# A change to a kernel

A Trainium2 kernel in raw Bass. Each change is traced through the code before it is run; then its result is given, and at the end why.

## The inputs

The reference program's inputs, by name, type and shape:

~~~text
x: float32 [4, 256, 256]
itok_BxS_13_99985: int32 [4, 256]
ctx_2048: float32 [4, 256, 256]
itok_BxS_0_1023: int32 [4, 256]
mask_BxSx4224_bf0: bool [4, 256, 528]
L0_ffn_gate_w: float32 [256, 768]
L0_ffn_up_w: float32 [256, 768]
L0_ffn_down_w: float32 [768, 256]
L0_ffn_gate_scale: float32 [768]
L0_ffn_up_scale: float32 [768]
L0_ffn_down_scale: float32 [256]
L1_ffn_w1: float32 [704, 256]
L1_ffn_w2: float32 [256, 704]
L1_ffn_w3: float32 [704, 256]
L2_xattn_wq: float32 [256, 256]
L2_xattn_wk: float32 [256, 256]
L2_xattn_wv: float32 [256, 256]
L2_xattn_wo: float32 [256, 256]
L2_ffn_gate_w: float32 [1024, 256]
L2_ffn_gate_b: float32 [1024]
L2_ffn_val_w: float32 [1024, 256]
L2_ffn_val_b: float32 [1024]
L2_ffn_out_w: float32 [256, 1024]
L2_ffn_out_b: float32 [256]
L3_xattn_W_kvc: float32 [256, 64]
L3_xattn_W_dq: float32 [256, 96]
L3_xattn_W_uq: float32 [96, 2048]
L3_xattn_W_qr: float32 [96, 1024]
L3_xattn_W_uk: float32 [64, 2048]
L3_xattn_W_kr: float32 [64, 64]
L3_xattn_W_uv: float32 [64, 2048]
L3_xattn_W_o: float32 [2048, 256]
L3_ffn_gate_w: float32 [256, 64]
L3_ffn_gate_proj_w: float32 [64, 256, 96]
L3_ffn_up_proj_w: float32 [64, 256, 96]
L3_ffn_down_proj_w: float32 [64, 96, 256]
~~~

## The kernel

This version passes the check below. Parts that the changes do not touch are left out, as marked.

~~~python
from contextlib import ExitStack
import numpy as np
import concourse.bass as bass
from concourse import mybir
F32 = mybir.dt.float32
F32R = mybir.dt.float32r
BF16 = mybir.dt.bfloat16
F16 = mybir.dt.float16
FP8 = mybir.dt.float8e4
I32 = mybir.dt.int32
U32 = mybir.dt.uint32
ALU = mybir.AluOpType
ACT = mybir.ActivationFunctionType
AX = mybir.AxisListType
P = 128
NT = 8
D = 256
EPS = 1e-5
MAGIC = 12582912.0
HALF = 1536.0
MAGIC_HALF = MAGIC + 0x6600
FAR = -float(2.0 ** 100)
# ... lines 23 to 29 stand in the diff
SC6 = float(np.float32(1.0) / np.sqrt(np.float32(192)))
WN = (("w1", 1408, 704 * 256), ("w3", 1408, 704 * 256), ("w2", 1536, 704 * 256), ("g2", 2048, 1 << 18),
      ("v2", 2048, 1 << 18), ("o2", 2048, 1 << 18))
class Count:
    def __init__(self, sem, base):
        self.sem, self.base = sem, base
    def at(self, n):
        return self.sem, self.base + n
class Signals:
    def __init__(self, nc, ctx):
        self.nc, self.ctx = nc, ctx
        self.sems, self.value = {}, {}
# ... lines 42 to 50 left out
class Room:
    def __init__(self, nc, at):
        self.nc, self.at = nc, at
    def __call__(self, name, shape, dt=F32):
# ... lines 55 to 57 left out
        n *= {F32: 4, F32R: 4, I32: 4, U32: 4, BF16: 2, FP8: 1}[dt]
        t = self.nc.alloc_sbuf_tensor_at(name, shape, dt, offset=self.at)
        self.at += (n + 31) // 32 * 32
        assert self.at <= self.nc.sbuf_usable_end
        return t
# ... lines 63 to 69 stand in the diff
    m.buf_out = nc.dram_tensor("rows_out", [NONE, D], F32, kind="Internal").ap()
    m.buf_bias = nc.dram_tensor("bias_parts", [3, 2048], BF16, kind="Internal").ap()
    a = Room(nc, (nc.sbuf_base + 31) // 32 * 32)
    m.X = a("X", [P, NT, D])
    hn = a.at
    m.HN = a("HN", [P, NT, D])
    m.ident, m.ones, m.before = [a(n, [P, P]) for n in ("ident", "ones", "before")]
    m.identb = a("identb", [P, P], BF16)
# ... lines 78 to 84 stand in the diff
    m.ids, m.seg = a("ids", [P, NT], I32), a("seg", [P, NT], I32)
    m.ge, m.em = a("ge", [P, 3, NT]), a("em", [P, 4, NT])
# ... lines 87 to 90 left out
    m.gw, m.rw = a("gw", [P, 6]), a("rw", [P, 6])
# ... lines 92 to 169 left out
    a.at = al.at
# ... lines 171 to 174 left out
    m.iota = a("iota", [P, 256])
    a = Room(nc, max(a.at, rest + 129312))
    seventh = a.at
    m.cosa = a("cosa", [P, 2, 256])
    m.sint = a("sint", [P, 256])
    top = a.at
# ... lines 181 to 203 left out
        both(m.w7f, m.w7l, a, e)
    assert a.at <= after_turned + 16384
# ... lines 206 to 219 stand in the diff
    assert a.at <= rest
    a = Room(nc, sixth)
    m.w7h.append(a("w7h3", [P, 640], F32R))
# ... lines 223 to 229 stand in the diff
        both(m.w7f, m.w7l, a, FIRST + e)
    m.sg7 = [a(f"sg7{i}", [96, 512]) for i in range(3)]
# ... lines 232 to 243 stand in the diff
    a = Room(nc, rest + NW * 5120 + 18 * 2048)
    m.rw7 += [a(f"rw7{i}", [P, 8, D]) for i in range(6, NT)]
    assert a.at <= seventh
def ffn_memory(a, ax, ag, al, tag, hid, bias):
# ... lines 248 to 256 left out
    if bias:
# ... lines 258 to 261 left out
    T.matmul(out, lh, rh, start=first, stop=False, **kw)
    T.matmul(out, lh, rl, start=False, stop=False, **kw)
    return T.matmul(out, ll, rh, start=False, stop=last, **kw)
# ... lines 265 to 275 stand in the diff
        V, m = self.nc.vector, self.m
        V.wait_ge(*x)
        V.bn_stats(m.st[:, t, :], m.X[:, t, :]).then_inc(self.bn.sem, 1)
        V.wait_ge(*self.bn.at(t + 1))
        V.bn_aggr(m.mv[:, t, :], m.st[:, t, :]).then_inc(self.mv.sem, 1)
    def vector_var(self, g):
        V, m = self.nc.vector, self.m
        p = slice(2 * g, 2 * g + 2)
        V.wait_ge(*self.mv.at(2 * g + 2))
        V.tensor_scalar(m.ve[:, p], m.mv[:, p, 1], EPS, self.width, ALU.add, ALU.mult).then_inc(self.var.sem, 1)
    def gpsimd_rstd(self, g):
        G, m = self.nc.gpsimd, self.m
        p = slice(2 * g, 2 * g + 2)
        G.wait_ge(*self.var.at(g + 1))
        G.tensor_tensor(m.rs[:, p], m.ve[:, p], m.neghalf[:], ALU.pow).then_inc(self.rstd.sem, 1)
    def vector_apply(self, g):
        V, m = self.nc.vector, self.m
        V.wait_ge(*self.rstd.at(g + 1))
# ... lines 294 to 299 stand in the diff
        if g >= 2:
            T.wait_ge(*self.htl.at(g - 1))
        for c in range(2):
            for j in range(2):
                i = T.transpose(m.B[g % 2][:, c * 256 + j * 128:c * 256 + j * 128 + 128],
                                m.HN[:, 2 * g + j, c * 128:c * 128 + 128], m.ident[:])
        i.then_inc(self.tr.sem, 1)
    def scalar_high(self, g):
        A, m = self.nc.scalar, self.m
# ... lines 309 to 312 left out
        V, m = self.nc.vector, self.m
# ... lines 314 to 342 left out
def begin(nc, io, m, sig):
# ... lines 344 to 349 left out
    def sync():
        S = nc.sync
        for g in range(4):
            S.dma_start(m.X[:, 2 * g:2 * g + 2, :], io["x"][:, 2 * g:2 * g + 2, :]).then_inc(m.ld_x[g].sem, 16)
# ... lines 354 to 363 left out
        for e in range(FIRST, LAST, 8):
            n = min(8, LAST - e)
            S.dma_start(m.buf_in[e * CAP:(e + n) * CAP, :].rearrange("(p r) n -> p r n", r=2 * n),
                        m.zt[0:96, :].unsqueeze(1).to_broadcast([96, 2 * n, ROW])).then_inc(m.zeroed.sem, 16)
    def gpsimd():
        G, c = nc.gpsimd, m.const
        G.memset(m.ident[:], 0.0).then_inc(c.sem, 1)
        G.wait_ge(*c.at(1))
        G.affine_select(out=m.ident[:], in_=m.ident[:], compare_op=ALU.not_equal, fill=1.0, base=0,
# ... lines 373 to 380 stand in the diff
        G.affine_select(out=m.before[:], in_=m.ones[:], compare_op=ALU.is_ge, fill=0.0, base=-1,
                        pattern=[[1, P]], channel_multiplier=-1).then_inc(c.sem, 1)
        G.tensor_copy(m.identb[:], m.ident[:]).then_inc(c.sem, 1)
        G.wait_ge(*c.at(10))
    return {"sync": sync, "gpsimd": gpsimd}
def l0x(nc, io, m, sig):
    T, V, A, G, B = nc.tensor, nc.vector, nc.scalar, nc.gpsimd, m.B
    norm = m.norm = Norm(nc, m, sig)
    x = m.x = sig("x", 32)
    done = m.xfinal = lambda t: x.at(16 * (t // 4) + 12 + t % 4 + 1)
    nxt = m.next_norm = Norm(nc, m, sig)
# ... lines 392 to 521 left out
def l0f(nc, io, m, sig):
    T, V, A, G, S, B = nc.tensor, nc.vector, nc.scalar, nc.gpsimd, nc.sync, m.B
# ... lines 524 to 528 left out
    nxt = m.next_norm = Norm(nc, m, sig, False, width=32.0)
# ... lines 530 to 561 left out
        for bank, wt in ((bg, gwv), (bu, uwv)):
# ... lines 563 to 593 left out
    def scalar():
        A.wait_ge(*m.ld_scale.at(48))
        A.wait_ge(*m.ld_ctx.at(16))
        for k in range(12):
            A.wait_ge(*up.at(k + 1))
            A.activation(m.sg0[k % 2][:], B[2 + 2 * (k % 2)][:], ACT.Silu,
                         scale=m.gs[:, k % 6:k % 6 + 1]).then_inc(gate.sem, 1)
# ... lines 601 to 662 left out
def l1x(nc, io, m, sig):
    T, V, A, G, S, B = nc.tensor, nc.vector, nc.scalar, nc.gpsimd, nc.sync, m.B
# ... lines 665 to 667 left out
    nxt = m.next_norm = Norm(nc, m, sig, False)
    hsh, hsl = sig("normed_hi", NT), sig("normed_lo", NT)
    sc, nm, ex, tr = [sig(n, 32) for n in ("scores", "neg_max", "exps", "probs_T")]
# ... lines 671 to 688 left out
        S.dma_start(m.iota[:], io["iota"].partition_broadcast(P)).then_inc(m.tabld.sem, 16)
# ... lines 690 to 795 left out
    def scalar():
        ffn = m.ahead[704]
        for k in range(20):
# ... lines 799 to 816 left out
            for i in heads:
                n = 2 * (k % 3) + i % 2
                A.wait_ge(*nm.at(2 * k + i % 2 + 1))
                for mc in range(2):
                    a = A.activation(m.p2[n][:, mc, :], B[2 * (k % 2) + i % 2][:, mc * 256:mc * 256 + 256], ACT.Exp,
                                     bias=m.nm2[n][:, mc:mc + 1], accum_out=m.su2[t % 2][:, mc, i:i + 1])
# ... lines 823 to 830 left out
    def vector():
        ffn = m.ahead[704]
        for k in range(20):
# ... lines 834 to 846 left out
            if k >= 5 and k % 2:
# ... lines 848 to 851 left out
                V.tensor_tensor(m.at2[t % 2][:], B[6][:, 0:256], m.rb2[t % 2][:], ALU.mult).then_inc(att.sem, 1)
# ... lines 853 to 870 left out
    def gpsimd_bias():
# ... lines 872 to 874 left out
        for i in range(2):
            G.tensor_scalar(m.bc[0][:, i, :], m.bc[0][:, i, :], m.rw[:, 3 + i:4 + i], 1.0, ALU.mult,
                            ALU.mult).then_inc(bsplit.sem, 1)
# ... lines 878 to 884 left out
    def gpsimd():
        for k in range(20):
# ... lines 887 to 895 left out
            if k >= 5 and k % 2:
                t = k // 2 - 2
                G.wait_ge(*att.at(t + 1))
                G.tensor_tensor(m.X[:, t, :], m.at2[t % 2][:], m.X[:, t, :], ALU.add).then_inc(x.sem, 1)
# ... lines 900 to 907 left out
def bitffn(nc, io, m, sig, f, hid, names, kidx, missing, bias, beside):
    T, V, A, G, S, B = nc.tensor, nc.vector, nc.scalar, nc.gpsimd, nc.sync, m.B
    nh, nk = hid // 2, (hid + 127) // 128
# ... lines 911 to 917 stand in the diff
    mx, mc, rc, dg, du = [sig(n, 4) for n in ("x_max", "x_clip", "x_recip", "x_gate_scale", "x_up_scale")]
    xq, xt, xqt, dm = [sig(n, NT) for n in ("x_quant", "x_quant_T", "x_quant_T_sbuf", "down")]
    hmx, hmc, hrc, dh, hq, ht, hqt = [sig(n, NT) for n in (
        "h_max", "h_clip", "h_recip", "h_scale", "h_quant", "h_quant_T", "h_quant_T_sbuf")]
    up, gate, hd = [sig(n, 2 * NT) for n in ("up", "gate", "hid_p" if bias else "hid")]
    if bias:
# ... lines 924 to 946 left out
    def tensor_turn_x(t):
# ... lines 948 to 958 left out
        xl = low_half(f.xf[t % 3][:], D)
        for c in range(2):
            i = T.transpose(pb[:, c * 128:c * 128 + 128], xl[:, c * 128:c * 128 + 128], m.identb[:])
        i.then_inc(xt.sem, 1)
# ... lines 963 to 1003 left out
    def scalar_turned_x(t):
        A.wait_ge(*xt.at(t + 1))
        A.activation(f.xqt[t % 2][:].rearrange("p c n -> p (c n)"), B[0][:].bitcast(F16)[:, 0:256], ACT.Copy,
                     bias=-HALF).then_inc(xqt.sem, 1)
        if bias:
            A.copy(f.xr[t % 2][0:9, :], B[0][:].bitcast(BF16)[0:9, 256:384]).then_inc(xr.sem, 1)
    def scalar_turned_h(t):
# ... lines 1011 to 1013 left out
        a = A.activation(f.hqt[t % 2][:, 0:full, :].rearrange("p c n -> p (c n)"), pb[:, 0:full * 128], ACT.Copy,
                         bias=-HALF)
# ... lines 1016 to 1018 left out
    def scalar_round_x(t):
# ... lines 1020 to 1022 left out
        A.activation(f.xf[t % 3][:], m.HN[:, t, :], ACT.Copy, scale=f.rc[:, t:t + 1],
                     bias=MAGIC_HALF).then_inc(xq.sem, 1)
    def scalar_round_h(t):
        A.wait_ge(*hrc.at(t + 1))
        A.activation(f.h[t % 3][:], f.h[t % 3][:], ACT.Copy, scale=f.hrc[:, t:t + 1],
                     bias=MAGIC_HALF).then_inc(hq.sem, 1)
# ... lines 1029 to 1044 left out
    def vector_max_h(t):
        w = slice(t, t + 1)
        V.wait_ge(*hd.at(2 * t + 2))
        V.tensor_reduce(f.hmx[:, w], f.h[t % 3][:], AX.X, ALU.max, apply_absolute_value=True).then_inc(hmx.sem, 1)
        V.wait_ge(*hmx.at(t + 1))
        V.tensor_scalar(f.hmc[:, w], f.hmx[:, w], EPS, 1.0 / 127.0, ALU.max, ALU.mult).then_inc(hmc.sem, 1)
        V.wait_ge(*hmc.at(t + 1))
        V.reciprocal(f.hrc[:, w], f.hmc[:, w]).then_inc(hrc.sem, 1)
    def vector_up(t):
# ... lines 1054 to 1057 left out
        for c2 in range(2):
            w = slice(c2 * nh, c2 * nh + nh)
            V.wait_ge(*gate.at(2 * t + c2 + 1))
            V.scalar_tensor_tensor(f.h[t % 3][:, w], B[3 + 2 * c2][:, 0:nh], f.du[:, t:t + 1], f.sg[c2][:], ALU.mult,
                                   ALU.mult).then_inc(hd.sem, 1)
    def vector_max_x(t):
        w, p = slice(t, t + 2), t // 2
        V.wait_ge(*norm.hn.at(t + 2))
        V.tensor_reduce(f.mx[:, w], m.HN[:, w, :], AX.X, ALU.max, apply_absolute_value=True).then_inc(mx.sem, 1)
        V.wait_ge(*mx.at(p + 1))
        V.tensor_scalar(f.mc[:, w], f.mx[:, w], EPS, 1.0 / 127.0, ALU.max, ALU.mult).then_inc(mc.sem, 1)
        V.wait_ge(*mc.at(p + 1))
        V.reciprocal(f.rc[:, w], f.mc[:, w]).then_inc(rc.sem, 1)
    def vector_add(t):
# ... lines 1072 to 1075 left out
        V.scalar_tensor_tensor(m.X[:, t, :], B[7][:, 0:D], f.dh[:, t:t + 1], m.X[:, t, :], ALU.mult,
                               ALU.add).then_inc(x.sem, 1)
    def vector():
# ... lines 1079 to 1082 left out
        for k in range(3, NT + 5):
# ... lines 1084 to 1087 left out
            if k == 4:
                norm.vector_apply(3)
# ... lines 1090 to 1092 left out
                nxt.vector_stats(k - 6, done(k - 6))
            if k in (7, 9, 11):
# ... lines 1095 to 1102 stand in the diff
                vector_add(k - 5)
    def gpsimd_scales(t):
# ... lines 1105 to 1108 left out
        G.tensor_scalar(f.dg[:, w], f.mc[:, w], m.gw[:, kidx[0]:kidx[0] + 1], 1.0, ALU.mult, ALU.mult).then_inc(dg.sem, 1)
        G.tensor_scalar(f.du[:, w], f.mc[:, w], m.gw[:, kidx[1]:kidx[1] + 1], 1.0, ALU.mult, ALU.mult).then_inc(du.sem, 1)
        if bias:
            G.wait_ge(*rc.at(p + 1))
            for i, r in enumerate((f.rc, f.r1, f.r2)):
                G.tensor_copy(f.r9[:, w, 3 * i:3 * i + 3], r[:, w].unsqueeze(2).to_broadcast([P, 2, 3])).then_inc(
# ... lines 1115 to 1120 left out
    def gpsimd_scale_h(t):
        w = slice(t, t + 1)
        G.wait_ge(*hmc.at(t + 1))
        G.tensor_scalar(f.dh[:, w], f.hmc[:, w], m.gw[:, kidx[2]:kidx[2] + 1], 1.0, ALU.mult, ALU.mult).then_inc(dh.sem, 1)
    def gpsimd_bias(t):
        G.tensor_tensor(m.X[:, t, :], m.X[:, t, :], m.bb[:], ALU.add).then_inc(xb.sem, 1)
    def gpsimd():
        norm.gpsimd_rstd(3)
        if bias:
            G.wait_ge(*m.biasld.at(48))
        for k in range(3, NT + 5):
# ... lines 1132 to 1134 left out
                gpsimd_scale_h(k - 3)
            if bias and k < NT + 3:
# ... lines 1137 to 1142 stand in the diff
    ahead.vector_max_x, ahead.gpsimd_scales = vector_max_x, gpsimd_scales
    parts = {"tensor": tensor, "scalar": scalar, "vector": vector, "gpsimd": gpsimd}
    if bias:
        parts["sync"] = sync
    return parts
def l2x(nc, io, m, sig):
    T, V, A, G, S, B = nc.tensor, nc.vector, nc.scalar, nc.gpsimd, nc.sync, m.B
    norm, prev = m.next_norm, m.xfinal
    x = m.x = sig("x", NT)
    done = m.xfinal = lambda t: x.at(t + 1)
    nxt = m.next_norm = Norm(nc, m, sig, False)
    pj, pjh, pjl = sig("qkv", 12), sig("qkv_hi", 12), sig("qkv_lo", 12)
    sc, nm, bi, ex, ri, tr = [sig(n, NT) for n in ("scores", "neg_max", "exp_bias", "exps", "recip", "probs_T")]
# ... lines 1156 to 1350 left out
    A, G = nc.scalar, nc.gpsimd
# ... lines 1352 to 1364 left out
def keys(nc, io, m, sig):
    T, V, A, G, S, B = nc.tensor, nc.vector, nc.scalar, nc.gpsimd, nc.sync, m.B
# ... lines 1367 to 1369 left out
    rope, turned, added, roph = [sig(n, c) for n, c in (
        ("rope_keys", 4), ("rope_turned", 4), ("rope_added", 2), ("rope_hi", 4))]
    m.keys_done = sig("keys", 4)
    unit, rows, m.rows_done = sig("ident_fp32r", 1), sig("value_rows", 1), sig("value_rows_sbuf", 1)
# ... lines 1374 to 1424 left out
    def scalar(k):
# ... lines 1426 to 1428 left out
        if 11 <= k < 13:
            for t in range(4 * k - 44, 4 * k - 40):
                A.activation(m.nm6[:, t, :], m.iota[:], ACT.Square,
                             bias=m.segf[:, t:t + 1]).then_inc(square.sem, 1)
# ... lines 1433 to 1480 left out
    T, V, A, G, B = nc.tensor, nc.vector, nc.scalar, nc.gpsimd, m.B
# ... lines 1482 to 1576 left out
def l3x(nc, io, m, sig):
    T, V, A, G, B = nc.tensor, nc.vector, nc.scalar, nc.gpsimd, m.B
# ... lines 1579 to 1581 left out
    m.next_norm = Norm(nc, m, sig, rows=m.row7[:, :, 0:D])
# ... lines 1583 to 1587 left out
    sc, mn, ex, ri, tr, pt = [sig(n, 64) for n in ("scores", "masked", "exps", "recip", "probs_T", "probs_T_sbuf")]
# ... lines 1589 to 1596 left out
        S = nc.sync
# ... lines 1598 to 1604 left out
    def tensor_query(k):
# ... lines 1606 to 1613 left out
        if k >= 14:
            g, ago = routing(2 * k - 1)
# ... lines 1616 to 1675 left out
    def tensor():
        for k in range(74):
# ... lines 1678 to 1687 left out
            if k >= 26:
                g, ago = routing(k)
# ... lines 1690 to 1697 left out
    def scalar():
        for k in range(74):
# ... lines 1700 to 1705 left out
            if 3 <= k < 67:
                k2 = k - 3
                A.wait_ge(*mn.at(k2 + 1))
                for s in range(2):
                    a = A.activation(m.p6[k2 % 5][:, s, :], m.sc6[k2 % 3][:, s, :], ACT.Exp,
                                     bias=m.mn6[k2 % 5][:, s:s + 1], scale=-1.0,
# ... lines 1712 to 1721 left out
            if k >= 26:
                g, ago = routing(k)
# ... lines 1724 to 1731 left out
    def vector():
        V.wait_ge(*m.window.at(1))
        for k in range(74):
            if k >= 26:
                g, ago = routing(k)
# ... lines 1737 to 1745 left out
            if 4 <= k < 68:
                j = (k - 4) % 5
                V.wait_ge(*ex.at(k - 3))
                V.reciprocal(m.ri6[j][:], m.su6[j][:]).then_inc(ri.sem, 1)
# ... lines 1750 to 1759 left out
            if k < 64 and k % 2 == 0:
                q, j = k // 2, k // 2 % 2
                V.wait_ge(*qp.at(q + 1))
                V.tensor_tensor(m.qs[j][:], B[1][:, 0:256], m.sint[:], ALU.mult).then_inc(qs.sem, 1)
                V.tensor_tensor(m.qf[j][:], B[0][:].rearrange("p (s n) -> p s n", s=2), m.cosa[:],
                                ALU.mult).then_inc(qf.sem, 1)
# ... lines 1766 to 1774 left out
            if k >= 26:
                g, ago = routing(k)
                if ago == 1:
# ... lines 1778 to 1786 stand in the diff
            if k >= 10 and k % 2 and (k - 10) // 2 % 8 == 7:
                g = (k - 10) // 16
                V.wait_ge(*y.at(8 * g + 8))
                for q in range(2):
                    t = 2 * g + q
                    V.tensor_tensor(m.X[:, t, :], B[7][:, q * 256:q * 256 + 256], m.X[:, t, :],
                                    ALU.add).then_inc(x.sem, 1)
    def gpsimd():
        r.gpsimd_small()
        for k in range(74):
            if 4 <= k < 68:
                j = (k - 4) % 5
                G.wait_ge(*ri.at(k - 3))
                for s in range(2):
                    i = G.tensor_scalar(m.p6[j][:, s, :], m.p6[j][:, s, :], m.ri6[j][:, s:s + 1], 1.0, ALU.mult,
                                        ALU.mult)
# ... lines 1803 to 1816 stand in the diff
        self.nc, self.io, self.m = nc, io, m
        self.ld = [sig(f"load{s}", 16 * (E7 // 8)) for s in range(8)]
        self.hi = sig("w7_hi", E7)
        self.lo_v, self.lo_g = sig("w7_lo_v", E7 - FIRST), sig("w7_lo_g", FIRST)
    def slot(self, e):
        return e if e < FIRST else FIRST + (e - FIRST) % NW
# ... lines 1823 to 1831 left out
        S, m = self.nc.sync, self.m
# ... lines 1833 to 1836 left out
        A, m = self.nc.scalar, self.m
# ... lines 1838 to 1840 left out
        V = self.nc.vector
# ... lines 1842 to 1845 left out
        G = self.nc.gpsimd
# ... lines 1847 to 1849 left out
class Router:
    def __init__(self, nc, io, m, sig):
        self.nc, self.io, self.m = nc, io, m
        self.norm = m.next_norm
        self.rld, self.bld = sig("load10", 16), sig("load11", 16)
        self.small, self.ht32, self.lg, self.lo, self.m8, self.mr, self.mk = [sig(n, c) for n, c in (
            ("ones_bf16", 2), ("normed_T_f32", 4), ("logits", 4), ("logits_sbuf", 4), ("top8", 8), ("replaced", 8),
            ("chosen", 4))]
        self.cnt, self.sl, self.s8, self.si = [sig(n, c) for n, c in (
# ... lines 1859 to 1866 stand in the diff
        S.dma_start(m.base7[:], self.io["base"]).then_inc(self.bld.sem, 16)
    def gpsimd_small(self):
# ... lines 1869 to 1874 stand in the diff
        self.norm.vector_var(g)
    def tensor_turn(self, g, bank):
        T, m = self.nc.tensor, self.m
        T.wait_ge(*self.norm.hn.at(2 * g + 2))
        for c in range(2):
            for j in range(2):
                i = T.transpose(bank[:, c * 256 + j * 128:c * 256 + j * 128 + 128],
                                m.row7[:, 2 * g + j, c * 128:c * 128 + 128], m.ident[:])
        i.then_inc(self.norm.tr.sem, 1)
    def scalar_turned(self, g, bank):
        A, m = self.nc.scalar, self.m
# ... lines 1886 to 1889 left out
        A, m = self.nc.scalar, self.m
# ... lines 1891 to 1894 left out
        V, m = self.nc.vector, self.m
# ... lines 1896 to 1900 left out
        T, m = self.nc.tensor, self.m
# ... lines 1902 to 1910 left out
    def vector_mask(self, g, bank):
        V, m, p = self.nc.vector, self.m, slice(2 * g, 2 * g + 2)
        V.wait_ge(*self.lg.at(g + 1))
        V.tensor_copy(m.lo7[:, p, :], bank[:, 0:128].rearrange("p (m n) -> p m n", m=2)).then_inc(self.lo.sem, 1)
        V.wait_ge(*self.lo.at(g + 1))
        for t in (2 * g, 2 * g + 1):
# ... lines 1917 to 1933 stand in the diff
            T.wait_ge(*self.bld.at(16))
            T.wait_ge(*self.small.at(2))
        T.wait_ge(*self.mk.at(g + 1))
        T.matmul(bank[:, 0:128], m.ones[0:1, :], m.base7[0:1, :], start=True, stop=False)
        for t in (2 * g, 2 * g + 1):
            o = bank[:, t % 2 * 64:t % 2 * 64 + 64]
            for q in range(t):
                T.matmul(o, m.oneb[:], m.mk7[:, q * 64:q * 64 + 64], start=False, stop=False)
# ... lines 1942 to 1944 left out
        T, m = self.nc.tensor, self.m
# ... lines 1946 to 1950 left out
    def vector_slots(self, g, bank):
        V, m, p = self.nc.vector, self.m, slice(2 * g, 2 * g + 2)
        V.wait_ge(*self.cnt.at(g + 1))
        V.tensor_tensor(m.sl7[:, p, :].rearrange("p m n -> p (m n)"), bank[:, 0:128],
                        m.mk7[:, 128 * g:128 * g + 128], ALU.mult).then_inc(self.sl.sem, 1)
        V.wait_ge(*self.sl.at(g + 1))
        for t in (2 * g, 2 * g + 1):
            V.max(m.s87[:, t, :], m.sl7[:, t, :]).then_inc(self.s8.sem, 1)
        V.wait_ge(*self.s8.at(2 * g + 2))
        V.tensor_scalar(m.si7[:, p, :], m.s87[:, p, :], -1.0, None, ALU.add).then_inc(self.si.sem, 1)
    def gpsimd_scatter(self, g, i):
        G, m = self.nc.gpsimd, self.m
# ... lines 1963 to 1990 stand in the diff
        V, m = self.nc.vector, self.m
        V.wait_ge(*self.total.at(1))
        V.reduce_max(m.top7[:], bank[0:1, 0:64], AX.X).then_inc(self.top.sem, 1)
        V.wait_ge(*self.top.at(1))
        V.tensor_scalar(m.fit7[:], m.top7[:], float(CAP), None, ALU.is_le).then_inc(m.fit.sem, 1)
class Dense:
    def __init__(self, nc, m, sig, runs, others=0):
        self.nc, self.m = nc, m
        self.up, self.gate, self.hid, self.hidh, self.hidl = [sig(n, runs + others) for n in (
            "up", "gate", "hid", "hid_hi", "hid_lo")]
        self.down = sig("down", 2 * runs + others)
# ... lines 2002 to 2005 left out
    def tensor_up(self, i, e, n, part, at=None):
        T, m = self.nc.tensor, self.m
# ... lines 2008 to 2018 left out
        A, m, n = self.nc.scalar, self.m, i % 2
# ... lines 2020 to 2023 left out
    def vector(self, i, at):
        V, m, n = self.nc.vector, self.m, i % 2
        V.wait_ge(*self.gate.at(at + 1))
        V.tensor_tensor(m.h7[n][:], m.B[self.up_banks(i)[1]][0:96, :], m.sg7[n][:], ALU.mult).then_inc(self.hid.sem, 1)
# ... lines 2028 to 2030 left out
        T, m, n = self.nc.tensor, self.m, i % 2
# ... lines 2032 to 2042 left out
        V, m = self.nc.vector, self.m
# ... lines 2044 to 2051 left out
def head(nc, io, m, sig):
    T, V, A, G, S, B = nc.tensor, nc.vector, nc.scalar, nc.gpsimd, nc.sync, m.B
# ... lines 2054 to 2103 left out
    def vector():
        r.vector_stats(3, prev)
        r.norm.vector_apply(3)
        for i in range(nd + 1):
# ... lines 2108 to 2111 left out
            if i == 0:
                r.vector_mask(3, bank)
# ... lines 2114 to 2122 stand in the diff
                dense.vector_add(q, e, n, 2 * q, x, lambda t: 4 * (q - 1) + t % 4 + 1 if e else 0)
            if i >= 3:
                w7.vector_low(FIRST + i - 3)
        for e in range(FIRST + nd - 2, FIRST + 8):
# ... lines 2127 to 2133 stand in the diff
    return {"tensor": tensor, "scalar": scalar, "vector": vector, "gpsimd": gpsimd, "sync": sync}
def few(nc, io, m, sig):
# ... lines 2136 to 2146 stand in the diff
    n_v, n_t = NT - len(by_tensor), len(by_tensor)
    red, x, out = sig("rows_sum", 3 * n_v), sig("x", 4 * nl + n_v), sig("st_out", 16 * NT)
# ... lines 2149 to 2153 left out
    def rows(buf, e):
        return buf[e * CAP:e * CAP + CAP, :].rearrange("(p r) n -> p r n", r=2)
    def part(s):
        n = s % 6
        return n // 2, slice(n % 2 * 256, n % 2 * 256 + CAP)
    def sync():
# ... lines 2160 to 2169 stand in the diff
                w7.sync_load(e)
        for y in range(NY):
            S.wait_ge(*ysc[y].at(32 * -(-(ns - y) // NY)))
# ... lines 2173 to 2175 left out
        for t in range(NT):
            S.wait_ge(*(xs.at(rank(t) + 1) if t in by_tensor else x.at(4 * nl + rank(t) + 1)))
# ... lines 2178 to 2190 stand in the diff
        wh, wl = w7.high(e), w7.low(e)
        T.wait_ge(*w7.low_done(e))
        T.wait_ge(*xl.at(s + 1))
# ... lines 2194 to 2201 left out
    def tensor_down(s):
# ... lines 2203 to 2206 left out
        if s >= 2:
            T.wait_ge(*ye.at(s - 1))
# ... lines 2209 to 2234 left out
    def tensor_sum(t):
# ... lines 2236 to 2241 left out
        T.matmul(B[6][:, 0:D], m.ident[:], m.X[:, t, :], start=False, stop=True).then_inc(summed.sem, 1)
    def scalar_gate(s):
        n, w = part(s)
        A.wait_ge(*up.at(s + 1))
        A.activation(m.sg7[s % 3][:, 0:CAP], B[2 + s % 2][0:96, 0:CAP], ACT.Silu).then_inc(gate.sem, 1)
    def scalar_turn(s):
        A.wait_ge(*xt.at(s + 1))
# ... lines 2249 to 2260 stand in the diff
        A.wait_ge(*hid.at(s + 1))
        A.copy(m.h7h[n][:, w], m.h7[n][:, w]).then_inc(hidh.sem, 1)
    def scalar():
        for k in range(ns + 11):
            if 7 <= k < ns + 7:
                scalar_gate(k - 7)
            if 4 <= k < ns + 4:
# ... lines 2268 to 2277 left out
        for t in by_tensor:
            A.wait_ge(*summed.at(rank(t) + 1))
            A.copy(m.X[:, t, :], B[6][:, 0:D]).then_inc(xs.sem, 1)
    def vector_turn(s):
        V.wait_ge(*xh.at(s + 1))
        V.tensor_tensor(m.x7l[s % 3][:], B[s % 2][:, 0:2 * CAP].rearrange("p (c n) -> p c n", c=2),
                        m.x7h[s % 3][:].bitcast(F32), ALU.subtract).then_inc(xl.sem, 1)
    def vector_low(s):
# ... lines 2286 to 2296 stand in the diff
        V.tensor_tensor(m.h7[n][:, w], B[2 + s % 2][0:96, CAP:2 * CAP], m.sg7[s % 3][:, 0:CAP],
                        ALU.mult).then_inc(hid.sem, 1)
    def vector_sum(t):
        r, n = m.rw7[t], 3 * rank(t)
        V.wait_ge(*rld[t].at(16))
        V.tensor_tensor(r[:, 0:4, :], r[:, 0:4, :], r[:, 4:8, :], ALU.add).then_inc(red.sem, 1)
        V.wait_ge(*red.at(n + 1))
        V.tensor_tensor(r[:, 0:2, :], r[:, 0:2, :], r[:, 2:4, :], ALU.add).then_inc(red.sem, 1)
        V.wait_ge(*red.at(n + 2))
        V.tensor_tensor(r[:, 0, :], r[:, 0, :], r[:, 1, :], ALU.add).then_inc(red.sem, 1)
    def vector():
        V.wait_ge(*prev.at(8 * FIRST))
        for k in range(ns + 9):
            if 5 <= k < ns + 5:
# ... lines 2311 to 2318 stand in the diff
            if 7 <= k < ns + 7:
                vector_gated(k - 7)
        for k in range(nl + 1):
            if k < nl:
                dense.vector(k, ns + k)
# ... lines 2324 to 2326 left out
        for t in range(NT):
# ... lines 2328 to 2332 left out
            V.tensor_tensor(m.X[:, t, :], m.X[:, t, :], m.rw7[t][:, 0, :], ALU.add).then_inc(x.sem, 1)
# ... lines 2334 to 2339 stand in the diff
                    out=m.buf_out, out_offset=bass.IndirectOffsetOnAxis(ap=m.di7[:, s, r:r + 1], axis=0),
                    in_=m.ye7[s % NY][:, r, :], in_offset=None, bounds_check=NONE - 1,
                    oob_is_err=False).then_inc(ysc[s % NY].sem, 16)
    return {"tensor": tensor, "scalar": scalar, "vector": vector, "gpsimd": gpsimd, "sync": sync}
def every(nc, io, m, sig):
    T, V, A, G, S = nc.tensor, nc.vector, nc.scalar, nc.gpsimd, nc.sync
# ... lines 2346 to 2349 left out
    def sync():
        for e in range(FIRST + NW, E7):
            S.wait_ge(*dense.down.at(4 * (e - NW - FIRST) + 4))
            w7.sync_load(e)
        S.wait_ge(*m.scattered.at(16 * 64))
        for t in range(NT):
            S.wait_ge(*x.at(4 * (runs - 2 + t // 4) + t % 4 + 1))
            S.dma_start(io["out"][:, t, :], m.X[:, t, :]).then_inc(out.sem, 16)
# ... lines 2358 to 2388 left out
    m, sig = Mem(), Signals(nc, ctx)
# ... lines 2390 to 2407 left out
    sig.value = {name: value.get(name, 0) for name in sig.sems}
# ... lines 2409 to 2422 left out
def layouts(i):
    a = {k: np.asarray(v) for k, v in i.items()}
    def rows(m, n=None):
        k = m.shape[0] // P
        return m.reshape(k, P, m.shape[1]).transpose(1, 0, 2).reshape(P, k * m.shape[1])
# ... lines 2428 to 2463 left out
    z["base"] = np.tile(np.arange(E7, dtype=np.float32) * CAP + 1, 2)[None]
# ... lines 2465 to 2467 left out
def kernel(**inputs):
# ... lines 2469 to 2472 left out
    for name, v in layouts(inputs).items():
        arrays[f"in_{name}"] = v
        io[name] = nc.dram_tensor(f"in_{name}", v.shape, mybir.dt.from_np(v.dtype), kind="ExternalInput").ap()
    io["out"] = nc.dram_tensor("out_0", (P, NT, D), F32, kind="ExternalOutput").ap()
# ... lines 2477 to 2480 left out
~~~

## The check

Each version is built for the chip and then run in the instruction-level simulator with its race detector on. The run must end, and the outputs must be finite and agree with the reference within bounds. A version can fail by a data race, a semaphore race, a deadlock, NaN or inf, wrong values, a read of memory that it has not written, or a refusal by the build. The simulator fills memory that was never written with NaN and refuses most reads of bytes that still belong to an earlier tile.

## Change 1, to the kernel above

~~~diff
--- before.py
+++ after.py
@@ -23,7 +23,8 @@
 E7 = 64
 CAP = 192
 FIRST, LAST = 4, 62
-ROW = D + 2 * E7
+ROW = 288
+S8, W8, BASE = D, D + 8, D + 16
 NONE = 8 * 1024
 RSC = float(1.0 / np.sqrt(np.float32(32)))
 SC4 = 1.0 / 16.0
@@ -63,7 +64,7 @@
 def both(whole, low, a, e):
     whole.append(Room(a.nc, a.at)(f"w7f{e}", [P, 640]))
     low.append(a(f"w7l{e}", [P, 640], F32R))
-NW, NX, NY = 12, 8, 4
+NW, NX, LOADS, NY = 12, 12, 8, 4
 def memory(nc, ctx, m):
     m.B = [ctx.enter_context(nc.psum_tensor(f"bank{i}", [P, 512], F32)) for i in range(8)]
     m.buf_in = nc.dram_tensor("slots_in", [E7 * CAP + 1024, ROW], F32, kind="Internal").ap()
@@ -78,7 +79,7 @@
     m.neghalf = a("neghalf", [P, 2])
     m.st = a("st", [P, NT, 6])
     m.mv = a("mv", [P, NT, 2])
-    m.ve, m.rs, m.idf, m.segf = [a(n, [P, NT]) for n in ("ve", "rs", "idf", "segf")]
+    m.ve, m.rs, m.sh, m.idf, m.segf = [a(n, [P, NT]) for n in ("ve", "rs", "sh", "idf", "segf")]
     m.zt = a("zt", [P, ROW])
     m.place = a("place", [P, NT])
     m.placei = a("placei", [P, NT], I32)
@@ -206,14 +207,16 @@
     a = Room(nc, ternary)
     m.hT32 = Room(nc, hn)("hT32", [P, 2, 1024])
     m.row7 = a("row7", [P, NT, ROW])
-    m.wt7 = m.row7[:, :, D:D + E7]
+    m.wt7 = a("wt7", [P, NT, E7])
     m.rg = a("rg", [P, 2, 64])
     m.base7 = a("base7", [1, 128])
     m.lo7 = a("lo7", [P, NT, 64])
     m.mk7 = a("mk7", [P, NT * 64], BF16)
     m.oneb, m.beforeb = a("oneb", [P, P], BF16), a("beforeb", [P, P], BF16)
     m.sl7 = a("sl7", [P, NT, 64])
-    m.m87, m.s87 = [a(n, [P, NT, 8]) for n in ("m87", "s87")]
+    m.m87, m.s87 = a("m87", [P, NT, 8]), m.row7[:, :, S8:W8]
+    m.my7i, m.my7 = [a(n, [96, LAST - FIRST, 2], dt) for n, dt in (("my7i", I32), ("my7", F32))]
+    m.rank7i, m.rank7 = [a(n, [96, 8], dt) for n, dt in (("rank7i", I32), ("rank7", F32))]
     m.si7 = a("si7", [P, NT, 8], U32)
     m.ng7, m.sm7, m.r7 = [a(n, [P, NT]) for n in ("ng7", "sm7", "r7")]
     m.top7, m.fit7 = a("top7", [1, 1]), a("fit7", [1, 1], I32)
@@ -223,7 +226,8 @@
     both(m.w7f, m.w7l, a, 3)
     assert a.at <= seventh
     a = Room(nc, top)
-    m.ex7, m.mr7 = a("ex7", [P, NT, 64]), a("mr7", [P, NT, 64])
+    m.ex7, m.mr7 = a("ex7", [P, 4, 64]), a("mr7", [P, 4, 64])
+    m.eq7 = [a(f"eq7{i}", [P, 8, E7]) for i in range(2)]
     a = Room(nc, rest)
     for e in range(NW):
         m.w7h.append(a(f"w7h{FIRST + e}", [P, 640], F32R))
@@ -232,12 +236,14 @@
     m.h7 = [a(f"h7{i}", [96, 512]) for i in range(3)]
     m.h7h, m.h7l = [[a(f"h7{n}{i}", [96, 512], F32R) for i in range(3)] for n in "hl"]
     assert a.at == rest + NW * 5120 + 12 * 2048
-    m.xe7 = [a(f"xe7{i}", [96, 2, ROW]) for i in range(NX)]
+    m.xe7 = a("xe7", [96, NX, 2, ROW])
     m.x7h, m.x7l = [[a(f"x7{n}{i}", [P, 2, CAP], F32R) for i in range(3)] for n in "hl"]
     m.ye7 = [a(f"ye7{i}", [96, 2, D]) for i in range(NY)]
-    m.wv7 = a("wv7", [96, LAST - FIRST, 2])
+    m.wd7 = a("wd7", [96, 2, LAST - FIRST, 2])
+    m.own7 = [a(f"own7{i}", [96, 8, 8]) for i in range(2)]
+    m.pick7 = [a(f"pick7{i}", [96, 2, 8, 8]) for i in range(2)]
     m.di7 = a("di7", [96, LAST - FIRST, 2], U32)
-    assert a.at <= seventh
+    assert a.at <= top + 4096
     a = Room(nc, rest)
     m.rw7 = [a(f"rw7{i}", [P, 8, D]) for i in range(6)]
     assert a.at <= rest + 10 * 5120
@@ -265,11 +271,11 @@
 def low_half(a, n):
     return a.bitcast(BF16).rearrange("p (n two) -> p n two", two=2)[:, 0:n, 0]
 class Norm:
-    def __init__(self, nc, m, sig, turned=True, rows=None, width=1.0):
+    def __init__(self, nc, m, sig, turned=True, rows=None, width=1.0, shifted=0):
         self.nc, self.m, self.width = nc, m, width
         self.rows = m.HN if rows is None else rows
         self.bn, self.mv, self.hn = sig("bn", NT), sig("meanvar", NT), sig("normed", NT)
-        self.var, self.rstd = sig("var", 4), sig("rstd", 4)
+        self.var, self.rstd, self.shift = sig("var", 4), sig("rstd", 4), sig("shift", shifted)
         if turned:
             self.tr, self.hth, self.htl = sig("normed_T", 4), sig("normed_T_hi", 4), sig("normed_T_lo", 4)
     def vector_stats(self, t, x):
@@ -294,6 +300,16 @@
         for t in (2 * g, 2 * g + 1):
             V.tensor_scalar(self.rows[:, t, :], m.X[:, t, :], m.mv[:, t, 0:1], m.rs[:, t:t + 1],
                             ALU.subtract, ALU.mult).then_inc(self.hn.sem, 1)
+    def gpsimd_apply(self, g):
+        G, m = self.nc.gpsimd, self.m
+        for t in (2 * g, 2 * g + 1):
+            G.wait_ge(*self.rstd.at(g + 1))
+            G.tensor_scalar(m.sh[:, t:t + 1], m.mv[:, t, 0:1], m.rs[:, t:t + 1], -1.0, ALU.mult,
+                            ALU.mult).then_inc(self.shift.sem, 1)
+        for t in (2 * g, 2 * g + 1):
+            G.wait_ge(*self.shift.at(t + 1))
+            G.tensor_scalar(self.rows[:, t, :], m.X[:, t, :], m.rs[:, t:t + 1], m.sh[:, t:t + 1], ALU.mult,
+                            ALU.add).then_inc(self.hn.sem, 1)
     def tensor_turn(self, g):
         T, m = self.nc.tensor, self.m
         T.wait_ge(*self.hn.at(2 * g + 2))
@@ -373,8 +389,8 @@
                         pattern=[[-1, P]], channel_multiplier=1).then_inc(c.sem, 1)
         G.memset(m.neghalf[:], -0.5).then_inc(c.sem, 1)
         G.memset(m.ones[:], 1.0).then_inc(c.sem, 1)
-        G.memset(m.zt[:, 0:D + E7], 0.0).then_inc(c.sem, 1)
-        G.memset(m.zt[:, D + E7:ROW], float(NONE)).then_inc(c.sem, 1)
+        G.memset(m.zt[:, 0:BASE], 0.0).then_inc(c.sem, 1)
+        G.memset(m.zt[:, BASE:ROW], float(NONE)).then_inc(c.sem, 1)
         G.iota(m.placei[:], pattern=[[1024, NT]], base=-1, channel_multiplier=8).then_inc(c.sem, 1)
         G.wait_ge(*c.at(7))
         G.tensor_copy(m.place[:], m.placei[:]).then_inc(c.sem, 1)
@@ -911,7 +927,7 @@
     norm, prev = m.next_norm, m.xfinal
     x = m.x_of[hid] = sig("x", NT)
     done = m.xfinal = lambda t: x.at(t + 1)
-    nxt = m.next_norm = Norm(nc, m, sig)
+    nxt = m.next_norm = Norm(nc, m, sig, shifted=6)
     wg = m.QW[names[0]][:].rearrange("p (c m) -> p c m", c=2)
     wu = m.QW[names[1]][:].rearrange("p (c m) -> p c m", c=2)
     wd = m.QW[names[2]][:].rearrange("p (c m) -> p c m", m=D)
@@ -1095,8 +1111,6 @@
                 nxt.vector_var((k - 7) // 2)
             if k in (10, 12):
                 nxt.vector_low((k - 10) // 2)
-            if k in (8, 10, 12):
-                nxt.vector_apply((k - 8) // 2)
             if k < NT + 2:
                 vector_up(k - 2)
             if k >= 5:
@@ -1137,6 +1151,7 @@
                 gpsimd_bias(k - 3)
             if k in (7, 9, 11):
                 nxt.gpsimd_rstd((k - 7) // 2)
+                nxt.gpsimd_apply((k - 7) // 2)
             beside["gpsimd"](k)
     ahead.tensor_turn_x, ahead.tensor_up = tensor_turn_x, tensor_up
     ahead.scalar_round_x, ahead.scalar_turned_x, ahead.scalar_gate = scalar_round_x, scalar_turned_x, scalar_gate
@@ -1778,9 +1793,11 @@
                     r.vector_stats(g, done)
                 if ago == 2:
                     r.norm.vector_apply(g)
-                if ago == 8:
-                    r.vector_places(g)
-                if ago == 9:
+                if ago in (9, 11):
+                    r.vector_own(2 * g + (ago - 9) // 2)
+                if ago in (10, 12):
+                    r.vector_row_weights(2 * g + (ago - 10) // 2)
+                if ago == 14:
                     r.vector_weights(g)
                 if ago == 13:
                     r.vector_low(g)
@@ -1803,14 +1820,16 @@
                 i.then_inc(pn.sem, 1)
             if k in (13, 17, 21, 25):
                 w7.gpsimd_low(k // 4 - 3)
+            if k == 24:
+                r.gpsimd_places()
             if k >= 26:
                 g, ago = routing(k)
                 if ago == 1:
                     r.norm.gpsimd_rstd(g)
-                if ago >= 10:
-                    r.gpsimd_scatter(g, ago - 10)
+                if ago >= 11:
+                    r.gpsimd_scatter(g, ago - 11)
                 elif g:
-                    r.gpsimd_scatter(g - 1, ago + 6)
+                    r.gpsimd_scatter(g - 1, ago + 5)
     return {"tensor": tensor, "scalar": scalar, "vector": vector, "gpsimd": gpsimd, "sync": sync}
 class Weights:
     def __init__(self, nc, io, m, sig):
@@ -1859,8 +1878,9 @@
             ("counts", 4), ("slots", 4), ("slots8", 8), ("slot_ids", 4))]
         self.total, self.top, m.fit = sig("totals", 1), sig("largest", 1), sig("fit", 1)
         m.scattered = sig("scattered", 16 * 64)
-        self.ng, self.ex, self.wt = sig("neg_top", 4), sig("exps_router", 8), sig("router_weights", 20)
-        self.places = sig("places", 8)
+        self.ng, self.ex, self.wt = sig("neg_top", 4), sig("exps_router", 8), sig("router_weights", 12)
+        self.rw = sig("row_weights", 48)
+        self.places = sig("places", 5)
     def sync(self):
         S, m = self.nc.sync, self.m
         S.dma_start(m.rg[:], self.io["rg"]).then_inc(self.rld.sem, 16)
@@ -1869,6 +1889,15 @@
         G, m = self.nc.gpsimd, self.m
         G.tensor_copy(m.oneb[:], m.ones[:]).then_inc(self.small.sem, 1)
         G.tensor_copy(m.beforeb[:], m.before[:]).then_inc(self.small.sem, 1)
+    def gpsimd_places(self):
+        G, m, c = self.nc.gpsimd, self.m, self.places
+        G.tensor_copy(m.row7[:, :, BASE], m.place[:]).then_inc(c.sem, 1)
+        G.iota(m.my7i[:], pattern=[[CAP, LAST - FIRST], [1, 2]], base=FIRST * CAP + 1,
+               channel_multiplier=2).then_inc(c.sem, 1)
+        G.iota(m.rank7i[:], pattern=[[1, 8]], base=1, channel_multiplier=0).then_inc(c.sem, 1)
+        G.wait_ge(*c.at(3))
+        G.tensor_copy(m.my7[:], m.my7i[:]).then_inc(c.sem, 1)
+        G.tensor_copy(m.rank7[:], m.rank7i[:]).then_inc(c.sem, 1)
     def vector_stats(self, g, x):
         for t in (2 * g, 2 * g + 1):
             self.norm.vector_stats(t, x(t))
@@ -1917,17 +1946,11 @@
             V.max(m.m87[:, t, :], m.lo7[:, t, :]).then_inc(self.m8.sem, 1)
         V.wait_ge(*self.m8.at(2 * g + 2))
         for t in (2 * g, 2 * g + 1):
-            V.match_replace(m.mr7[:, t, :], m.m87[:, t, :], m.lo7[:, t, :], -3.0e38).then_inc(self.mr.sem, 1)
+            V.match_replace(m.mr7[:, t % 4, :], m.m87[:, t, :], m.lo7[:, t, :], -3.0e38).then_inc(self.mr.sem, 1)
         V.wait_ge(*self.mr.at(2 * g + 2))
-        V.tensor_tensor(m.mk7[:, 128 * g:128 * g + 128].rearrange("p (m n) -> p m n", m=2), m.mr7[:, p, :],
+        V.tensor_tensor(m.mk7[:, 128 * g:128 * g + 128].rearrange("p (m n) -> p m n", m=2), m.mr7[:, 2 * (g % 2):2 * (g % 2) + 2, :],
                         m.lo7[:, p, :], ALU.is_lt).then_inc(self.mk.sem, 1)
         V.tensor_scalar(m.ng7[:, p], m.m87[:, p, 0], -1.0, None, ALU.mult).then_inc(self.ng.sem, 1)
-    def vector_places(self, g):
-        V, m = self.nc.vector, self.m
-        V.wait_ge(*self.mk.at(g + 1))
-        for t in (2 * g, 2 * g + 1):
-            V.tensor_tensor_scan(m.row7[:, t, D + E7:ROW], m.ones[:, 0:E7], m.mk7[:, t * 64:t * 64 + 64],
-                                 m.place[:, t:t + 1], ALU.mult, ALU.add).then_inc(self.places.sem, 1)
     def tensor_count(self, g, bank):
         T, m = self.nc.tensor, self.m
         if g == 0:
@@ -1963,28 +1986,47 @@
         t, j = 2 * g + i // 8, i % 8
         if i == 0:
             G.wait_ge(*self.si.at(g + 1))
-            G.wait_ge(*self.places.at(2 * g + 2))
-            G.wait_ge(*self.wt.at(5 * g + 5))
             if g == 0:
+                G.wait_ge(*self.places.at(5))
                 G.wait_ge(*m.zeroed.at(16 * 8))
+        if j == 0:
+            G.wait_ge(*self.rw.at(6 * t + 6))
         G.indirect_dma_start(out=m.buf_in, out_offset=bass.IndirectOffsetOnAxis(ap=m.si7[:, t, j:j + 1], axis=0),
                              in_=m.row7[:, t, :], in_offset=None).then_inc(m.scattered.sem, 16)
     def scalar_exps(self, g):
         A, m = self.nc.scalar, self.m
         A.wait_ge(*self.ng.at(g + 1))
         for t in (2 * g, 2 * g + 1):
-            A.activation(m.ex7[:, t, :], m.lo7[:, t, :], ACT.Exp, bias=m.ng7[:, t:t + 1]).then_inc(self.ex.sem, 1)
+            A.activation(m.ex7[:, t % 4, :], m.lo7[:, t, :], ACT.Exp, bias=m.ng7[:, t:t + 1]).then_inc(self.ex.sem, 1)
+    def vector_own(self, t):
+        V, m = self.nc.vector, self.m
+        eq = m.eq7[t % 2]
+        if t % 2 == 0:
+            V.wait_ge(*self.ex.at(t + 2))
+        V.wait_ge(*self.s8.at(t + 1))
+        V.tensor_tensor(eq[:], m.sl7[:, t, :].unsqueeze(1).to_broadcast([P, 8, E7]),
+                        m.s87[:, t, :].unsqueeze(2).to_broadcast([P, 8, E7]), ALU.is_equal).then_inc(self.rw.sem, 1)
+        V.wait_ge(*self.rw.at(6 * t + 1))
+        V.tensor_tensor(eq[:], eq[:], m.ex7[:, t % 4, :].unsqueeze(1).to_broadcast([P, 8, E7]),
+                        ALU.mult).then_inc(self.rw.sem, 1)
+    def vector_row_weights(self, t):
+        V, m = self.nc.vector, self.m
+        w = m.row7[:, t, W8:BASE]
+        V.wait_ge(*self.rw.at(6 * t + 2))
+        V.reduce_sum(w, m.eq7[t % 2][:], AX.X).then_inc(self.rw.sem, 1)
+        V.wait_ge(*self.rw.at(6 * t + 3))
+        V.reduce_sum(m.sm7[:, t:t + 1], w, AX.X).then_inc(self.rw.sem, 1)
+        V.wait_ge(*self.rw.at(6 * t + 4))
+        V.reciprocal(m.r7[:, t:t + 1], m.sm7[:, t:t + 1]).then_inc(self.rw.sem, 1)
+        V.wait_ge(*self.rw.at(6 * t + 5))
+        V.tensor_scalar(w, w, m.r7[:, t:t + 1], None, ALU.mult).then_inc(self.rw.sem, 1)
     def vector_weights(self, g):
         V, m, p = self.nc.vector, self.m, slice(2 * g, 2 * g + 2)
-        V.wait_ge(*self.ex.at(2 * g + 2))
-        V.tensor_tensor(m.wt7[:, p, :], m.ex7[:, p, :],
+        V.tensor_tensor(m.wt7[:, p, :], m.ex7[:, 2 * (g % 2):2 * (g % 2) + 2, :],
                         m.mk7[:, 128 * g:128 * g + 128].rearrange("p (m n) -> p m n", m=2),
                         ALU.mult).then_inc(self.wt.sem, 1)
-        V.wait_ge(*self.wt.at(5 * g + 1))
-        V.reduce_sum(m.sm7[:, p], m.wt7[:, p, :], AX.X).then_inc(self.wt.sem, 1)
-        V.wait_ge(*self.wt.at(5 * g + 2))
-        V.reciprocal(m.r7[:, p], m.sm7[:, p]).then_inc(self.wt.sem, 1)
-        V.wait_ge(*self.wt.at(5 * g + 3))
+        V.wait_ge(*self.wt.at(3 * g + 1))
+        V.wait_ge(*self.rw.at(12 * g + 11))
         for t in (2 * g, 2 * g + 1):
             V.tensor_scalar(m.wt7[:, t, :], m.wt7[:, t, :], m.r7[:, t:t + 1], None, ALU.mult).then_inc(self.wt.sem, 1)
     def vector_fit(self, bank):
@@ -2114,9 +2156,13 @@
             if i == 2:
                 r.vector_low(3)
                 r.vector_fit(bank)
-            if i == 1:
-                r.vector_places(3)
+            if i in (1, 2):
+                r.vector_own(5 + i)
+                r.vector_row_weights(5 + i)
+            if i == 3:
                 r.vector_weights(3)
+            if i == FIRST + 1:
+                V.wait_ge(*r.wt.at(12))
             if i >= 1:
                 q = i - 1
                 e, n = of(q)
@@ -2127,7 +2173,7 @@
             w7.vector_low(e)
     def gpsimd():
         r.norm.gpsimd_rstd(3)
-        for i in range(7, 16):
+        for i in range(6, 16):
             r.gpsimd_scatter(2, i)
         for i in range(16):
             r.gpsimd_scatter(3, i)
@@ -2136,11 +2182,13 @@
     T, V, A, G, S, B = nc.tensor, nc.vector, nc.scalar, nc.gpsimd, nc.sync, m.B
     w7, prev, last = m.weights, m.x, m.xlast
     ns, nl = LAST - FIRST, 2 * (E7 - LAST)
+    batches = -(-ns // 4)
     dense = Dense(nc, m, sig, nl, ns)
     up, gate, hid, hidh, hidl, down = dense.up, dense.gate, dense.hid, dense.hidh, dense.hidl, dense.down
-    xld = [sig(f"load{8 + s}" if s < 4 else f"ld_rows{s}", 16 * -(-ns // NX)) for s in range(NX)]
-    xt, xh, xl, meta, ye = [sig(n, c) for n, c in (
-        ("normed_T", ns), ("normed_T_hi", ns), ("normed_T_lo", ns), ("row_meta", 2 * ns), ("rows_out_sbuf", ns))]
+    xld = [sig(f"load{8 + s}" if s < 4 else f"ld_rows{s}", 16 * -(-ns // LOADS)) for s in range(LOADS)]
+    xt, xh, xl, ye = [sig(n, c) for n, c in (
+        ("normed_T", ns), ("normed_T_hi", ns), ("normed_T_lo", ns), ("rows_out_sbuf", ns))]
+    meta = sig("row_meta", 5 * batches)
     ysc = [sig(f"placed{y}", 32 * -(-ns // NY)) for y in range(NY)]
     rld = [sig(f"load{t}", 16) for t in range(NT)]
     by_tensor = (2, 5)
@@ -2160,10 +2208,11 @@
         S.wait_ge(*m.scattered.at(16 * 64))
         for k in range(ns + 2):
             if k < ns:
-                if k >= NX:
-                    S.wait_ge(*xt.at(k - NX + 1))
-                    S.wait_ge(*meta.at(2 * (k - NX + 1)))
-                S.dma_start(m.xe7[k % NX][:], rows(m.buf_in, FIRST + k)).then_inc(xld[k % NX].sem, 16)
+                if k >= LOADS:
+                    S.wait_ge(*xt.at(k - LOADS + 1))
+                if k >= NX and k % 4 == 0:
+                    S.wait_ge(*meta.at(5 * (k - NX) // 4 + 5))
+                S.dma_start(m.xe7[:, k % NX], rows(m.buf_in, FIRST + k)).then_inc(xld[k % LOADS].sem, 16)
             e = FIRST + 1 + k
             if FIRST + NW <= e < E7:
                 S.wait_ge(*down.at(e - NW - FIRST + 1))
@@ -2178,13 +2227,13 @@
             S.dma_start(io["out"][:, t, :], m.X[:, t, :]).then_inc(out.sem, 16)
         S.wait_ge(*out.at(16 * NT))
     def tensor_turn(s):
-        T.wait_ge(*xld[s % NX].at(16 * (s // NX + 1)))
+        T.wait_ge(*xld[s % LOADS].at(16 * (s // LOADS + 1)))
         if s >= 2:
             T.wait_ge(*xl.at(s - 1))
         for c in range(2):
             for r in range(2):
                 i = T.transpose(B[s % 2][:, c * CAP + r * 96:c * CAP + r * 96 + 96],
-                                m.xe7[s % NX][:, r, c * 128:c * 128 + 128], m.ident[0:96, 0:96])
+                                m.xe7[:, s % NX, r, c * 128:c * 128 + 128], m.ident[0:96, 0:96])
         i.then_inc(xt.sem, 1)
     def tensor_up(s):
         e = FIRST + s
@@ -2249,12 +2298,12 @@
         A.copy(m.x7h[s % 3][:], B[s % 2][:, 0:2 * CAP].rearrange("p (c n) -> p c n", c=2)).then_inc(xh.sem, 1)
     def scalar_out(s):
         A.wait_ge(*down.at(s + 1))
-        A.wait_ge(*meta.at(2 * s + 2))
+        A.wait_ge(*meta.at(5 * (s // 4) + 4))
         if s >= NY:
             A.wait_ge(*ysc[s % NY].at(32 * (s // NY)))
         for r in range(2):
             i = A.activation(m.ye7[s % NY][:, r, :], B[4 + s % 2][0:96, r * 256:r * 256 + 256], ACT.Copy,
-                             scale=m.wv7[:, s, r:r + 1])
+                             scale=m.wd7[:, 0, s, r:r + 1])
         i.then_inc(ye.sem, 1)
     def scalar_hidden(s):
         n, w = part(s)
@@ -2286,11 +2335,31 @@
         n, w = part(s)
         V.wait_ge(*hidh.at(s + 1))
         V.tensor_tensor(m.h7l[n][:, w], m.h7[n][:, w], m.h7h[n][:, w].bitcast(F32), ALU.subtract).then_inc(hidl.sem, 1)
-    def vector_meta(s):
-        e = FIRST + s
-        V.wait_ge(*xld[s % NX].at(16 * (s // NX + 1)))
-        V.tensor_copy(m.wv7[:, s, :], m.xe7[s % NX][:, :, D + e]).then_inc(meta.sem, 1)
-        V.tensor_copy(m.di7[:, s, :], m.xe7[s % NX][:, :, D + E7 + e]).then_inc(meta.sem, 1)
+    def vector_meta(n):
+        b, step = divmod(n, 4)
+        n = min(4, ns - 4 * b)
+        at = slice(4 * b % NX, 4 * b % NX + n)
+        o = m.own7[b % 2][:, 0:2 * n, :]
+        v = m.pick7[b % 2][:, :, 0:2 * n, :]
+        if step == 0:
+            V.wait_ge(*xt.at(4 * b + n))
+            V.tensor_tensor(o, m.xe7[:, at, :, S8:W8].rearrange("p e r j -> p (e r) j"),
+                            m.my7[:, 4 * b:4 * b + n, :].rearrange("p e r -> p (e r)").unsqueeze(2).to_broadcast(
+                                [96, 2 * n, 8]), ALU.is_equal).then_inc(meta.sem, 1)
+        if step == 1:
+            V.wait_ge(*meta.at(5 * b + 1))
+            V.tensor_tensor(v[:, 0], o, m.xe7[:, at, :, W8:BASE].rearrange("p e r j -> p (e r) j"),
+                            ALU.mult).then_inc(meta.sem, 1)
+            V.tensor_tensor(v[:, 1], o, m.rank7[:].unsqueeze(1).to_broadcast([96, 2 * n, 8]),
+                            ALU.mult).then_inc(meta.sem, 1)
+        if step == 2:
+            V.wait_ge(*meta.at(5 * b + 3))
+            V.reduce_sum(m.wd7[:, :, 4 * b:4 * b + n, :].rearrange("p k e r -> p k (e r)"), v, AX.X).then_inc(
+                meta.sem, 1)
+        if step == 3:
+            V.wait_ge(*meta.at(5 * b + 4))
+            V.tensor_tensor(m.di7[:, 4 * b:4 * b + n, :], m.wd7[:, 1, 4 * b:4 * b + n, :], m.xe7[:, at, :, BASE],
+                            ALU.add).then_inc(meta.sem, 1)
     def vector_gated(s):
         n, w = part(s)
         V.wait_ge(*gate.at(s + 1))
@@ -2311,8 +2380,8 @@
                 vector_turn(k - 5)
             if k >= 9:
                 vector_low(k - 9)
-            if 4 <= k < ns + 4:
-                vector_meta(k - 4)
+            if 7 <= k < 7 + 4 * batches:
+                vector_meta(k - 7)
             e = FIRST + k - 4
             if FIRST + 8 <= e < E7:
                 w7.vector_low(e)
@@ -2334,6 +2403,8 @@
     def gpsimd():
         G.wait_ge(*m.cleared.at(16 * 8))
         for s in range(ns):
+            if s % 4 == 0:
+                G.wait_ge(*meta.at(5 * (s // 4) + 5))
             G.wait_ge(*ye.at(s + 1))
             for r in range(2):
                 G.indirect_dma_start(
~~~

### Trace

1. Hunks in order.
- `ROW` 384 to 288; `S8, W8, BASE` = 256, 264, 272.
- `NX` 8 to 12; `LOADS` = 8.
- New `m.sh`.
- `wt7` gets its own tensor; `s87` becomes `row7[:, :, 256:264]`; new `my7i`, `my7`, `rank7i`, `rank7`.
- `ex7`, `mr7` shrink to 4 slots; new `eq7` x2.
- `xe7` is one tensor; `wd7`, `own7`, `pick7`; assert now `top + 4096`.
- `Norm`: semaphore `shift`, `gpsimd_apply`.
- `zt` memsets split at `BASE`.
- `bitffn`: `shifted=6`; apply moves from VectorE to GpSimd.
- `l3x`: `vector_own`, `vector_row_weights`, `vector_weights` at ago 14; `gpsimd_places` at k = 24; scatters one step later.
- `Router`: semaphores `wt` 12, `rw` 48, `places` 5; `vector_places` removed; new scatter waits.
- `head`: own and row weights for t = 6, 7; scatters from i = 6.
- `few`: loads, `meta` in batches of 4, new waits.

2. Space. In `ternary`: `row7` shrinks by 8·96·4 = 3072; additions are `wt7` 2048, `my7i` and `my7` 480 each, ranks 32 each, total 3072. Net zero, so `assert a.at <= rest` holds. `zt` shrinks by 384 and `sh` adds 32.
At `top`: 1024 + 1024 + 2·2048 = 6144, against 4096 before. The end of that room is not printed.
From `rest`: 61440 + 24576 = 86016; `xe7` 12·2·288·4 = 27648, giving 113664; `x7h`, `x7l` 6·1536 = 9216, 122880; `ye7` 8192, 131072; `wd7` 928, 132000; `own7` 512, 132512; `pick7` 1024, 133536; `di7` 480, 134016. `seventh` ≥ rest + 129312, `top` = seventh + 3072, so the limit is at least rest + 136480. The assert holds. The tail of `ye7` and what follows now cover `cosa`, `sint` and part of `ex7`, `mr7`. Their first writes in `few` follow `m.scattered.at(16 * 64)` through load and transpose; every scatter follows `rw`, which follows `mk` and the `l3x` vector work. `vector_weights(3)` reads `ex7` on VectorE and is closed by `V.wait_ge(*r.wt.at(12))` in `head`, provided the loop reaches i = 5; `nd` is not printed.

3. `gpsimd_apply(g)` for g = 0, 1, 2 gives 6 increments of `shift`, waits at t + 1 ≤ 6. Both pointer scalars are F32 in SBUF. `sh` reads `mv` after `rstd`, which follows `var`, `mv`, `bn` and `done`, so the read of `X` is ordered too. Value: x·rs − mean·rs, equal up to rounding.

4. Does the write to `m.HN[:, t, :]` overtake this layer's readers of `HN`? The readers are `scalar_round_x(t)` and `vector_max_x(t)`. `done(t)` is `vector_add(t)`, whose `B[7]` comes from the quantised row t, so both precede it. The same chain covers `sh` and `rs` across layers, although GpSimd program order alone would not.

5. Semaphore `hn` now has two producers: GpSimd for counts 1 to 6, VectorE `norm.vector_apply(3)` for 7 and 8. Can VectorE increment early? It waits `rstd.at(4)`, raised by `gpsimd_rstd(3)`, issued in the next phase after `gpsimd_apply(2)`. The Trainium skill, GPSIMD Engine Reference, says consecutive Pool instructions are no barrier between cores, but each core takes instructions in turn and an instruction completes only when all eight are done. So the pow completes after every core finished its share of the applies. Counts 1 to 6 stay GpSimd's. Waits on `hn` in the next phase are partly left out.

6. `routing` is not printed. The old scatter arithmetic (`ago >= 10` gives i from 0, then ago + 6) implies period 16; `head` started group 2 at 7, so k = 73 scattered (2, 6). Now ago 11..16 gives i 0..5, ago 1..10 gives 6..15; k = 73 scatters (2, 5) and `head` continues from 6. All 64 scatters are issued.

7. `rw` counts: own(2g) at ago 9 gives 12g+1, +2; row_weights(2g) at 10 gives +3..+6; ago 11 and 12 give +7..+12. The waits `6t+1` to `6t+5` match, total 48. `head` does t = 6, 7 in the same order. `eq7[t % 2]` is reread by the reduce and rewritten a group later, after waits on later `rw` counts. `vector_own` waits `s8.at(t + 1)`, raised by VectorE itself; the ago of `vector_slots` is left out, and the wait also closes the read of `sl7`. Odd t relies on the `ex.at(t + 2)` wait of the even t before it.

8. Slot reuse of `ex7`: `scalar_exps(g + 2)` waits `ng`, issued on VectorE after `vector_weights(g)` and after `wt.at(3g + 1)` was awaited. `mr7` reuse is two groups apart with `mk` consumed between.

9. Who writes each column of `row7` before the scatter reads `m.row7[:, t, :]`, all 288 columns? 0:256 `vector_apply`; 256:264 `V.max`; 264:272 `vector_row_weights`; column 272 `G.tensor_copy(m.row7[:, :, BASE], m.place[:])`. Columns 273:288 have no writer under the name `row7`. Before the change 256:320 and 320:384 were fully written. The room starts at `Room(nc, ternary)`, an address named for earlier weights, so those 60 bytes per tile hold an earlier tensor's data or nothing. The first scatter, g = 0, i = 0 at ago 11, reads them after passing `si.at(1)`, `places.at(5)`, `zeroed`, `rw.at(6)`. These columns never enter arithmetic; but most reads of bytes that belong to an earlier tile are refused. This read happens on every schedule.

10. `gpsimd_places` at k = 24 has no wait of its own before writing `row7`, `my7i`, `rank7i` in the reused room. Earlier in the same loop GpSimd waits `ri.at(k - 3)`, which follows `l3x` work; whether the old tenant's last reader precedes that is not printed. Its copies of `my7i` and `rank7i` wait `c.at(3)`.

11. `few`: ns = 58, batches = 15, last n = 2 in slots 8:10. Load k = 12 waits `meta.at(5)`, k = 16 `meta.at(10)`, k = 56 `5·44 // 4 + 5` = 60, batch 11, rows 44..47, slots 8..11: correct. `xld[k % 8]` is reused only after `xt.at(k - 7)`. Batch b runs at k = 7+4b..10+4b, last 66, within `range(67)`. Step 0 waits `xt.at(4b + 4)`, needing loads up to 4b + 3, which need batch b − 3: no cycle there. `scalar_out` needs step 2 of its batch; its place in the loop is left out.

12. Values: `my7` = (4+e)·192 + 1 + 2p + r matches slot id + 1. Destination = place + rank, rank 1..8, place = 1024t + 8p − 1: unique and in range. Empty rows give weight 0 and index 8192, dropped by `bounds_check`. Eight distinct positive slots make `is_equal` one-hot.

13. Weighing: semaphore counts close. The certain item is step 9, the scatter's read of `row7[:, 0, 273:288]`, never written under that name in reused space. Races of steps 5 and 10 are only possible. The forecast is a refused read of unwritten or foreign bytes at the first scatter.

Verdict before the run: it reads memory that it has not written, or goes out of bounds (chance of passing: 35 in 100).

### Result

The version read memory that it had not written, or went out of bounds.

~~~text
RuntimeError: Attempt to read data for sbuf tensor row7_310 (id: 267) accessed memory that's potentially conflicting with
  - q_w1_81 (line 60, 
~~~

## Trying a fix

Step 9 found it. The message's `row7_310` is `row7`, whose columns 273:288 no line writes; some of their bytes still belong to `q_w1_81`, an earlier tenant. Line 60 is the allocation in `Room`; the message is cut there. `gpsimd_places` must fill `BASE:ROW` before the scatter.

~~~diff
--- before.py
+++ after.py
@@ -1892,5 +1892,6 @@
     def gpsimd_places(self):
         G, m, c = self.nc.gpsimd, self.m, self.places
-        G.tensor_copy(m.row7[:, :, BASE], m.place[:]).then_inc(c.sem, 1)
+        G.tensor_copy(m.row7[:, :, BASE:ROW],
+                      m.place[:].unsqueeze(2).to_broadcast([P, NT, ROW - BASE])).then_inc(c.sem, 1)
         G.iota(m.my7i[:], pattern=[[CAP, LAST - FIRST], [1, 2]], base=FIRST * CAP + 1,
                channel_multiplier=2).then_inc(c.sem, 1)
~~~

All 288 columns now have writers before the first scatter: 0:256, 256:264, 264:272 and 272:288. Column `BASE` keeps its value, the other 15 are padding, and `places` still counts to 5, which the scatter awaits. No space is added. The copy writes more of the reused room at k = 24, where likely earlier waits order it after `q_w1`'s readers. A race or a fault in the batched `few` path may still be hidden. Chance of passing: 72 in 100.

The patched version passed the check.

The run confirms that filling `BASE:ROW` closes the refused read and that the race detector finds nothing in the wider write at k = 24; the patched version was not run on a chip. The patch cures the fault and gives up no part of the change. That earlier waits order the write after `q_w1`'s readers is a guess at left-out lines. The race or `few` fault that the forecast feared did not appear.

## Why change 1 failed

The rule is the checker's: most reads of bytes still owned by an earlier tensor are refused, and the message shows this one. Before the change `vector_weights` wrote columns 256:320 and `vector_places` wrote 320:384, so the whole row was covered. By the printed code the padding only travels to `buf_in` and `xe7`, where no read uses it, so only the checker objects (chip not run).

The trace in hindsight. Step 9 decided it, by the real cause. Step 2 is false in "Net zero": it leaves out that `s87` gives up its own 8·8·4 = 256 bytes when it moves into `row7`, so the room ends 256 bytes lower; the assert still holds. Step 11 gives step 0's wait as `xt.at(4b + 4)`; that is false for the last batch, where n = 2 and `V.wait_ge(*xt.at(4 * b + n))` waits for 58. Steps 2, 6, 7, 10 and 11 rested on left-out lines (`nd`, `routing`, loop places). The lines that steps 5 and 10 doubted keep their order in the patched version, where the race detector raised nothing; that settles the simulator only.

To carry over. When a row layout is repacked or padded and a DMA or another instruction reads the whole row, list the writer of every column, padding included, through the tensor or a view of it. In reused SBUF space an unwritten pad still belongs to the earlier tensor and the simulator refuses most reads of it.
